# Top-two-of-four selection rewritten as direct win counts with one mask per member, with the Scalar and Vector schedules rearranged around it

A Trainium2 kernel in raw Bass, reviewed for correctness before it was run.

## The reference

~~~python
import numpy as np
import jax
import jax.numpy as jnp
def _softmax(x, axis=-1):
    return jax.nn.softmax(x, axis=axis)
def _gelu(x):
    return jax.nn.gelu(x, approximate=True)
def _silu(x):
    return jax.nn.silu(x)
def _sigmoid(x):
    return jax.nn.sigmoid(x)
def _layernorm(x, axis=-1, eps=1e-05):
    m = jnp.mean(x, axis=axis, keepdims=True)
    v = jnp.var(x, axis=axis, keepdims=True)
    return (x - m) / jnp.sqrt(v + eps)
def _scatter_add(tgt, idx, src, axis=0):
    return tgt.at[idx].add(src)
def _segment_sum(src, seg, n):
    return jax.ops.segment_sum(src, seg, n)
kernel_name = 'mk_adaln_ffn_d1_seqx_r8_c01dde'
def setup_inputs(seed: int=0):
    np.random.seed(seed)
    _w = jnp.asarray
    def _rec_inputs():
        import jax
        import jax.numpy as jnp
        _rk = jax.random.key(seed)
        x = -7.109e-05 + 0.9999 * jax.random.normal(jax.random.fold_in(_rk, 1), (32, 32, 256), jnp.float32)
        _lenS = 32 - jax.random.randint(jax.random.fold_in(_rk, 7), (32,), 0, max(1, 32 // 4) + 1, jnp.int32)
        _lenS2 = 32 - jax.random.randint(jax.random.fold_in(_rk, 8), (32,), 0, max(1, 32 // 4) + 1, jnp.int32)
        itok_B_1_198 = jax.random.randint(jax.random.fold_in(_rk, 11), (32,), 1, 199, jnp.int32)
        return (x, itok_B_1_198)
    x, itok_B_1_198 = _rec_inputs()
    def _L0_cond_setup():
        import jax, jax.numpy as jnp
        import numpy as np
        B, C, T = (128, 32, 256)
        S, D = (200, 32)
        key = jax.random.key(seed)
        k1, k2, k3 = jax.random.split(key, 3)
        x = jax.random.normal(k1, (B, C, T), dtype=jnp.float32)
        conditions = jax.random.randint(k2, (B,), 0, S, dtype=jnp.int64)
        weights = jax.random.normal(k3, (S, C, D), dtype=jnp.float32) / jnp.sqrt(jnp.float32(C))
        return {'x': x, 'conditions': conditions, 'weights': weights}
    _L0_cond_all = _L0_cond_setup()
    _L0_cond_in = {k: v for k, v in _L0_cond_all.items() if k in ('weights',)}
    del _L0_cond_all
    def _L0_ffn_setup():
        import jax, jax.numpy as jnp
        import numpy as np
        def _sparsify_2to4(h):
            B, S, I = h.shape
            g = h.reshape(B, S, I // 4, 4)
            a = jnp.abs(g)
            _, idx = jax.lax.top_k(a, 2)
            pos = jnp.arange(4)
            mask = (pos == idx[..., 0:1]) | (pos == idx[..., 1:2])
            return (g * mask.astype(g.dtype)).reshape(B, S, I)
        key = jax.random.key(seed)
        k1, k2, k3, k4 = jax.random.split(key, 4)
        B, S, H, I = (4, 256, 256, 1024)
        x = jax.random.normal(k1, (B, S, H), dtype=jnp.float32)
        w_gate = jax.random.normal(k2, (H, I), dtype=jnp.float32) / np.sqrt(H)
        w_up = jax.random.normal(k3, (H, I), dtype=jnp.float32) / np.sqrt(H)
        w_down = jax.random.normal(k4, (I, H), dtype=jnp.float32) / np.sqrt(I)
        return {'x': x, 'w_gate': w_gate, 'w_up': w_up, 'w_down': w_down}
    _L0_ffn_all = _L0_ffn_setup()
    _L0_ffn_in = {k: v for k, v in _L0_ffn_all.items() if k in ('w_gate', 'w_up', 'w_down')}
    del _L0_ffn_all
    return {'x': x, 'itok_B_1_198': itok_B_1_198, 'L0_cond_weights': _L0_cond_in['weights'], 'L0_ffn_w_gate': _L0_ffn_in['w_gate'], 'L0_ffn_w_up': _L0_ffn_in['w_up'], 'L0_ffn_w_down': _L0_ffn_in['w_down']}
def reference(x, itok_B_1_198, L0_cond_weights, L0_ffn_w_gate, L0_ffn_w_up, L0_ffn_w_down):
    import jax
    import jax.numpy as jnp
    def _L0_cond_ref(x, conditions, weights):
        import jax, jax.numpy as jnp
        import numpy as np
        B, C, T = (128, 32, 256)
        S, D = (200, 32)
        w = weights[conditions]
        return jnp.einsum('bct,bcd->bdt', x, w)
    def _L0_ffn_ref(x, w_gate, w_up, w_down):
        import jax, jax.numpy as jnp
        import numpy as np
        def _sparsify_2to4(h):
            B, S, I = h.shape
            g = h.reshape(B, S, I // 4, 4)
            a = jnp.abs(g)
            _, idx = jax.lax.top_k(a, 2)
            pos = jnp.arange(4)
            mask = (pos == idx[..., 0:1]) | (pos == idx[..., 1:2])
            return (g * mask.astype(g.dtype)).reshape(B, S, I)
        h = jax.nn.silu(jnp.einsum('bsh,hi->bsi', x, w_gate)) * jnp.einsum('bsh,hi->bsi', x, w_up)
        h_sparse = _sparsify_2to4(h)
        return jnp.einsum('bsi,ih->bsh', h_sparse, w_down)
    x = x + _L0_ffn_ref(_L0_cond_ref(x, itok_B_1_198, L0_cond_weights), L0_ffn_w_gate, L0_ffn_w_up, L0_ffn_w_down)
    return x
_drawn_inputs = setup_inputs
def setup_inputs(seed=0):
    import zlib
    import numpy as np
    out = dict(_drawn_inputs(seed))
    spreads = {}
    factors = {}
    for name, (base, spread) in spreads.items():
        noise = np.random.default_rng([zlib.crc32(name.encode()), seed]).standard_normal(out[name].shape)
        drawn = base * np.exp(spread * noise) if base else spread * noise
        out[name] = jnp.asarray(drawn.astype(out[name].dtype))
    for name, factor in factors.items():
        out[name] = (out[name] * factor).astype(out[name].dtype)
    return out
~~~

## The kernel before

This version passed the check below.

~~~python
import concourse.bass as bass
from concourse import mybir
from contextlib import ExitStack
def adaln_ffn(nc: bass.Bass, x: bass.AP, cond: bass.AP, cond_w: bass.AP, w_gate: bass.AP,
              w_up: bass.AP, w_down: bass.AP, out: bass.AP):
    f32 = mybir.dt.float32
    f32r = mybir.dt.float32r
    bf16 = mybir.dt.bfloat16
    i32 = mybir.dt.int32
    ALU = mybir.AluOpType
    ACT = mybir.ActivationFunctionType
    P = 128
    B, C, T = x.shape
    S, _, D = cond_w.shape
    I = w_gate.shape[1]
    NB = P // C
    NG = B // NB
    KT = T // P
    M = 4
    NQ = I // (M * P)
    NH = 2
    TH = B * D // NH
    GH = NG // NH
    UNITS = [(half, q) for half in range(NH) for q in range(NQ)]
    PAIRS = len(UNITS) * M
    RING = 3
    BANKS = 8
    WARM_START = 17
    LAST = len(UNITS) - 1
    SPLIT = [0, 2]
    DOWN_AFTER = {14: [0], 15: [1]}
    HI, LO = 0, 1
    EARLY = 1
    EARLY_UNITS = [0, LAST]
    x_v = x.rearrange("(g b) c t -> (b c) g t", b=NB)
    out_v = out.rearrange("(g b) c t -> (b c) g t", b=NB)
    gate_v = w_gate.rearrange("(k p) (q n) -> p k q n", p=P, q=NQ)
    up_v = w_up.rearrange("(k p) (q n) -> p k q n", p=P, q=NQ)
    down_v = w_down.rearrange("(q p j) h -> p q (j h)", q=NQ, j=M)
    table_v = cond_w.rearrange("s c d -> s (c d)")
    ctx = ExitStack()
    with ctx:
        def sb(name, shape, dt):
            return ctx.enter_context(nc.sbuf_tensor(name, shape, dt))
        def sem(name):
            return ctx.enter_context(nc.semaphore(name))
        x_sb = sb("x_sb", [P, NG, T], f32)
        cond_sb = sb("cond_sb", [B, 1], i32)
        raw_w = [sb("gate_raw", [P, NQ, KT, M * P], f32), sb("up_raw", [P, NQ, KT, M * P], f32)]
        down_raw = sb("down_raw", [P, NQ, M * T], f32)
        w_hl = [sb("gate_hl", [P, 2, NQ, KT, M, P], f32r), sb("up_hl", [P, 2, NQ, KT, M, P], f32r)]
        down_hl = sb("down_hl", [P, 2, M * T], f32r)
        h_hl = sb("h_hl", [P, len(SPLIT), 2, M, TH], f32r)
        y_hl = sb("y_hl", [P, 2, NH, KT, TH], f32r)
        warm = sb("warm", [P, TH], bf16)
        silu = sb("silu", [P, 3, TH], f32)
        h = sb("h", [P, len(UNITS), M, TH], f32)
        a = sb("a", [P, 2, M, TH], f32)
        mix_row = h[0:B, 1, 0:2].rearrange("b m t -> b (m t)")
        mix_c = h[0:C, 1, 2:4].rearrange("c m t -> c (m t)").rearrange("c (d b) -> c d b", b=B)
        mix_diag = a[:, 1, 0:2].rearrange("p m t -> p (m t)").rearrange(
            "p (g b d) -> p g b d", g=NG, b=NB)
        wins = sb("wins", [P, 3, 2, TH], bf16)
        far = sb("far", [P, 2, TH], bf16)
        score = sb("score", [P, 2, TH], bf16)
        near3 = sb("near3", [P, 2, TH], bf16)
        limit = sb("limit", [P, 2, 2, TH], bf16)
        bank = [ctx.enter_context(nc.psum_tensor(f"bank{i}", [P, TH], f32)) for i in range(BANKS)]
        cond_in = sem("cond_in")
        x_in = [sem(f"x_in{i}") for i in range(NH)]
        w_in = [[sem(f"gate_in{q}") for q in range(NQ)], [sem(f"up_in{q}") for q in range(NQ)]]
        down_in = sem("down_in")
        gather_sent = sem("gather_sent")
        mix_in = sem("mix_in")
        zero_done = sem("zero_done")
        diag_done = sem("diag_done")
        mixed = sem("mixed")
        y_hi = sem("y_hi")
        y_lo = sem("y_lo")
        w_hi = sem("w_hi")
        w_lo = sem("w_lo")
        pair_done = sem("pair_done")
        silu_done = sem("silu_done")
        h_done = sem("h_done")
        abs_done = sem("abs_done")
        chain = sem("chain")
        near_done = sem("near_done")
        near3_done = sem("near3_done")
        masked = sem("masked")
        down_done = sem("down_done")
        out_done = sem("out_done")
        down_hi = sem("down_hi")
        down_lo = sem("down_lo")
        h_hi = sem("h_hi")
        h_lo = sem("h_lo")
        warm_zero = sem("warm_zero")
        table_loaded = sem("table_loaded")
        stored = sem("stored")
        block = ctx.enter_context(nc.Block())
        def gate_bank(n):
            return bank[2 * (n % RING)]
        def up_bank(n):
            return bank[2 * (n % RING) + 1]
        def y_bank(k):
            return bank[2 * RING + k]
        def down_bank(g):
            return bank[2 * RING + g] if g < 2 else bank[2 * ((PAIRS - RING + g // 2 - 1) % RING) + g % 2]
        W_ORDER = [(q, w) for q in range(NQ) for w in range(2)]
        @block.sync
        def _(sp):
            sp.dma_start(cond_sb[:], cond.rearrange("(b one) -> b one", one=1)).then_inc(cond_in, 16)
            sp.wait_ge(gather_sent, 1)
            sp.dma_start(raw_w[1][:, 0], up_v[:, :, 0, :]).then_inc(w_in[1][0], 16)
            sp.dma_start(raw_w[0][:, 1], gate_v[:, :, 1, :]).then_inc(w_in[0][1], 16)
            sp.dma_start(raw_w[1][:, 1], up_v[:, :, 1, :]).then_inc(w_in[1][1], 16)
            sp.dma_start(x_sb[:, GH:NG, :], x_v[:, GH:NG, :]).then_inc(x_in[1], 16)
            sp.dma_start(down_raw[:], down_v).then_inc(down_in, 16)
            for g in range(NG):
                sp.wait_ge(out_done, g + 1)
                sp.dma_start(out_v[:, g, :], x_sb[:, g, :]).then_inc(stored, 16)
            sp.wait_ge(stored, 16 * NG)
        @block.gpsimd
        def _(pool):
            nc.gpsimd.memset(warm[:], 0.0).then_inc(warm_zero, 1)
            nc.gpsimd.memset(mix_diag, 0.0).then_inc(zero_done, 1)
            pool.wait_ge(cond_in, 16)
            nc.gpsimd.indirect_dma_start(
                out=mix_row, out_offset=None, in_=table_v,
                in_offset=bass.IndirectOffsetOnAxis(ap=cond_sb[:], axis=0),
                engine_sem=gather_sent,
            ).then_inc(mix_in, 16)
        @block.scalar
        def _(act):
            act.dma_start(x_sb[:, 0:GH, :], x_v[:, 0:GH, :]).then_inc(x_in[0], 16)
            if EARLY:
                act.dma_start(raw_w[0][:, 0, 0], gate_v[:, 0, 0, :]).then_inc(w_in[0][0], 16)
            act.wait_ge(gather_sent, 1)
            if EARLY:
                act.dma_start(raw_w[0][:, 0, 1], gate_v[:, 1, 0, :]).then_inc(w_in[0][0], 16)
            else:
                act.dma_start(raw_w[0][:, 0], gate_v[:, :, 0, :]).then_inc(w_in[0][0], 16)
            def high_weights(q, w):
                act.wait_ge(w_in[w][q], 32 if EARLY and (q,w)==(0,0) else 16)
                for k in range(KT):
                    nc.scalar.activation(w_hl[w][:, HI, q, k], raw_w[w][:, q, k].rearrange("p (g j) -> p j g", j=M),
                                         ACT.Copy).then_inc(w_hi, 1)
            def high_y(half):
                for k in range(KT):
                    act.wait_ge(mixed, KT * half + k + 1)
                    nc.scalar.activation(y_hl[:, HI, half, k], y_bank(k)[:], ACT.Copy).then_inc(y_hi, 1)
            def gate_silu(n):
                act.wait_ge(pair_done, n + 1)
                if n >= 3:
                    act.wait_ge(h_done, n - 2)
                nc.scalar.activation(silu[:, n % 3], gate_bank(n)[:], ACT.Silu).then_inc(silu_done, 1)
            def absolute(n):
                u, j = divmod(n, M)
                act.wait_ge(h_done, n + 1)
                if j == 0 and u >= 2:
                    act.wait_ge(masked, 2 * (u - 1))
                nc.scalar.activation(a[:, u % 2, j], h[:, u, j], ACT.Abs).then_inc(abs_done, 1)
            def high_down():
                act.wait_ge(down_in, 16)
                nc.scalar.activation(down_hl[:, HI], down_raw[:, 0], ACT.Copy).then_inc(down_hi, 1)
            def high_h(u, i):
                act.wait_ge(masked, 2 * u + i + 1)
                nc.scalar.activation(h_hl[:, SPLIT.index(u), HI, i::2], h[:, u, i::2],
                                     ACT.Copy).then_inc(h_hi, 1)
            def triple(u):
                act.wait_ge(near_done, u + 1 + sum(e <= u for e in EARLY_UNITS))
                nc.scalar.activation(near3[:], wins[:, 2], ACT.Copy, scale=3.0).then_inc(near3_done, 1)
            act.wait_ge(warm_zero, 1)
            nc.scalar.activation(silu[:, 0, 0:2], warm[:, 0:2], ACT.Silu).then_inc(table_loaded, 1)
            high_weights(0, 0)
            high_y(0)
            high_weights(0, 1)
            high_weights(1, 0)
            high_weights(1, 1)
            act.wait_ge(table_loaded, 1)
            for n in range(PAIRS):
                u, j = divmod(n, M)
                gate_silu(n)
                if u in EARLY_UNITS:
                    absolute(n)
                elif j >= 1:
                    absolute(n - 1)
                if j == 0 and u >= 1:
                    triple(u - 1)
                if n == 1:
                    high_y(1)
                elif n == 2:
                    high_down()
                if u - 1 in SPLIT and j >= 2:
                    high_h(u - 1, j - 2)
                if u not in EARLY_UNITS and j == M - 1:
                    absolute(n)
            triple(LAST)
        @block.vector
        def _(dve):
            steps = [0]
            def step(instruction):
                steps[0] += 1
                instruction.then_inc(chain, 1)
            def settle():
                dve.wait_ge(chain, steps[0])
            def diagonal():
                dve.wait_ge(mix_in, 16)
                step(nc.vector.transpose(mix_c, mix_row.rearrange("b (c d) -> b d c", c=C)))
                settle()
                dve.wait_ge(zero_done, 1)
                for b in range(NB):
                    last = nc.vector.tensor_copy(mix_diag[b * C:(b + 1) * C, :, b, :],
                                                 mix_c[:, :, b::NB].rearrange("c d g -> c g d"))
                    last.then_inc(diag_done, 1)
            def low_weights(q, w):
                dve.wait_ge(w_in[w][q], 32 if EARLY and (q,w)==(0,0) else 16)
                for k in range(KT):
                    dve.wait_ge(w_hi, KT * W_ORDER.index((q, w)) + k + 1)
                    nc.vector.tensor_tensor(w_hl[w][:, LO, q, k], raw_w[w][:, q, k].rearrange("p (g j) -> p j g", j=M),
                                            w_hl[w][:, HI, q, k].bitcast(f32), ALU.subtract).then_inc(w_lo, 1)
            def low_y(half):
                for k in range(KT):
                    dve.wait_ge(mixed, KT * half + k + 1)
                    dve.wait_ge(y_hi, KT * half + k + 1)
                    nc.vector.tensor_tensor(y_hl[:, LO, half, k], y_bank(k)[:],
                                            y_hl[:, HI, half, k].bitcast(f32), ALU.subtract).then_inc(y_lo, 1)
            def product(n):
                u, j = divmod(n, M)
                dve.wait_ge(silu_done, n + 1)
                nc.vector.tensor_tensor(h[:, u, j], up_bank(n)[:], silu[:, n % 3],
                                        ALU.mult).then_inc(h_done, 1)
            def compare_near(u):
                au = a[:, u % 2]
                dve.wait_ge(abs_done, M * (u + 1))
                dve.wait_ge(near3_done, u)
                nc.vector.tensor_tensor(wins[:, 2], au[:, 0::2], au[:, 1::2],
                                        ALU.is_ge).then_inc(near_done, 1)
            def compare_far(u, i):
                au = a[:, u % 2]
                settle()
                if i == 0:
                    step(nc.vector.tensor_tensor(wins[:, 0], au[:, 0:2], au[:, 2:4], ALU.is_ge))
                else:
                    step(nc.vector.tensor_tensor(wins[:, 1], au[:, 0:2], au[:, 3:1:-1], ALU.is_ge))
            def compare_early(u, j):
                au = a[:, u % 2]
                settle()
                if j == 2:
                    dve.wait_ge(abs_done, M * u + j)
                    if u > 0:
                        dve.wait_ge(near3_done, u)
                    nc.vector.tensor_tensor(wins[:, 2, 0], au[:, 0], au[:, 1], ALU.is_ge).then_inc(near_done, 1)
                dve.wait_ge(abs_done, M * u + j + 1)
                for i in (0, 1):
                    row, column = {(0, 2): (0, 0), (1, 3): (0, 1), (0, 3): (1, 0), (1, 2): (1, 1)}[i, j]
                    step(nc.vector.tensor_tensor(wins[:, row, column], au[:, i], au[:, j], ALU.is_ge))
                if j == 3:
                    nc.vector.tensor_tensor(wins[:, 2, 1], au[:, 2], au[:, 3], ALU.is_ge).then_inc(near_done, 1)
            def sum_up(u):
                settle()
                step(nc.vector.tensor_tensor(far[:], wins[:, 0], wins[:, 1], ALU.add))
                settle()
                step(nc.vector.tensor_tensor(score[:, 0], far[:, 0], far[:, 1], ALU.add))
                settle()
                step(nc.vector.tensor_scalar(score[:, 1], score[:, 0], -1.0, 4.0, ALU.mult, ALU.add))
            def tally(u):
                settle()
                dve.wait_ge(near3_done, u + 1)
                if u >= 1:
                    dve.wait_ge(masked, 2 * u)
                step(nc.vector.tensor_tensor(limit[:, 0], score[:], near3[:], ALU.add))
                step(nc.vector.tensor_tensor(limit[:, 1], score[:], near3[:], ALU.subtract))
            def mask(u, i):
                settle()
                nc.vector.scalar_tensor_tensor(h[:, u, i::2], limit[:, i], (4.0, 1.0)[i], h[:, u, i::2],
                                               ALU.is_ge, ALU.mult).then_inc(masked, 1)
            def low_down():
                dve.wait_ge(down_hi, 1)
                nc.vector.tensor_tensor(down_hl[:, LO], down_raw[:, 0], down_hl[:, HI].bitcast(f32),
                                        ALU.subtract).then_inc(down_lo, 1)
            def low_h(u, i):
                su = SPLIT.index(u)
                dve.wait_ge(masked, 2 * u + i + 1)
                dve.wait_ge(h_hi, 2 * su + i + 1)
                nc.vector.tensor_tensor(h_hl[:, su, LO, i::2], h[:, u, i::2],
                                        h_hl[:, su, HI, i::2].bitcast(f32), ALU.subtract).then_inc(h_lo, 1)
            def output(g):
                dve.wait_ge(down_done, g + 1)
                nc.vector.tensor_tensor(x_sb[:, g, :], down_bank(g)[:, 0:T], x_sb[:, g, :],
                                        ALU.add).then_inc(out_done, 1)
            diagonal()
            low_weights(0, 0)
            low_y(0)
            low_weights(0, 1)
            low_weights(1, 0)
            low_weights(1, 1)
            for n in range(PAIRS):
                u, j = divmod(n, M)
                product(n)
                if n == 1:
                    low_y(1)
                if u == 1:
                    if j == 0:
                        sum_up(0)
                        tally(0)
                    elif j == 1:
                        mask(0, 0)
                        mask(0, 1)
                elif u >= 2:
                    if j == 0:
                        compare_near(u - 1)
                        compare_far(u - 1, 0)
                        compare_far(u - 1, 1)
                    elif j == 1:
                        sum_up(u - 1)
                        tally(u - 1)
                        mask(u - 1, 0)
                    elif j == 2:
                        mask(u - 1, 1)
                if u - 1 in SPLIT and j >= 2:
                    low_h(u - 1, j - 2)
                if n == 3:
                    low_down()
                if u in EARLY_UNITS and j >= 2:
                    compare_early(u, j)
            sum_up(LAST)
            tally(LAST)
            mask(LAST, 0)
            mask(LAST, 1)
            for g in range(NG):
                output(g)
        @block.tensor
        def _(pe):
            def warm_up(times):
                for _ in range(times):
                    nc.tensor.matmul(bank[0][:], warm[:, 0:P], warm[:], start=True, stop=True)
            def mixing(half):
                pe.wait_ge(x_in[half], 16)
                if half > 0:
                    pe.wait_ge(y_lo, KT * half)
                pe.wait_ge(diag_done, NB)
                for k in range(KT):
                    for i in range(GH):
                        g = half * GH + i
                        last = nc.tensor.matmul(y_bank(k)[:, i * P:(i + 1) * P],
                                                x_sb[:, g, k * P:(k + 1) * P],
                                                mix_diag[:, g].rearrange("p b d -> p (b d)"),
                                                start=True, stop=True)
                    last.then_inc(mixed, 1)
            def split_product(dst, w, q, half, j):
                terms = [(s, m, k) for s, ms in ((HI, (HI, LO)), (LO, (HI,))) for k in range(KT) for m in ms]
                for i, (s, m, k) in enumerate(terms):
                    if half == 0 and j == 0:
                        pe.wait_ge(w_hi if s == HI else w_lo, KT * W_ORDER.index((q, w)) + k + 1)
                    if q == 0 and j == 0:
                        pe.wait_ge(y_hi if m == HI else y_lo, KT * half + k + 1)
                    last = nc.tensor.matmul(dst, w_hl[w][:, s, q, k, j], y_hl[:, m, half, k],
                                            start=i == 0, stop=i == len(terms) - 1)
                return last
            def gate_up(n):
                u, j = divmod(n, M)
                half, q = UNITS[u]
                if n >= RING:
                    pe.wait_ge(h_done, n - RING + 1)
                for w, dst in ((0, gate_bank(n)), (1, up_bank(n))):
                    last = split_product(dst[:], w, q, half, j)
                last.then_inc(pair_done, 1)
            def down(g, qs):
                half, i = divmod(g, GH)
                tokens = slice(i * P, (i + 1) * P)
                dst = down_bank(g)[:, 0:T]
                for q in qs:
                    u = half * NQ + q
                    if u in SPLIT:
                        assert q == 0
                        pe.wait_ge(h_lo, 2 * (SPLIT.index(u) + 1))
                        hs = h_hl[:, SPLIT.index(u)]
                    else:
                        pe.wait_ge(masked, 2 * (u + 1))
                    for j in range(M):
                        cols = slice(j * T, (j + 1) * T)
                        first, end = q == 0 and j == 0, q == NQ - 1 and j == M - 1
                        if u in SPLIT:
                            nc.tensor.matmul(dst, hs[:, HI, j, tokens], down_hl[:, HI, cols], start=first, stop=False)
                            nc.tensor.matmul(dst, hs[:, HI, j, tokens], down_hl[:, LO, cols], start=False, stop=False)
                            last = nc.tensor.matmul(dst, hs[:, LO, j, tokens], down_hl[:, HI, cols],
                                                    start=False, stop=end)
                        else:
                            last = nc.tensor.matmul(dst, h[:, u, j, tokens], down_raw[:, q, cols],
                                                    start=first, stop=end)
                if qs[-1] == NQ - 1:
                    last.then_inc(down_done, 1)
            pe.wait_ge(warm_zero, 1)
            warm_up(WARM_START)
            mixing(0)
            for n in range(PAIRS):
                if n == 2:
                    mixing(1)
                gate_up(n)
                for g in DOWN_AFTER.get(n, []):
                    if g == 0:
                        pe.wait_ge(down_in, 16)
                        pe.wait_ge(down_lo, 1)
                        pe.wait_ge(y_lo, KT * NH)
                    down(g, range(NQ))
            for g in (2, 3):
                pe.wait_ge(h_done, PAIRS - RING + 1)
                down(g, range(NQ))
            for q in range(NQ):
                for g in range(GH, NG):
                    if q == 0:
                        pe.wait_ge(h_done, PAIRS - RING + g // 2)
                    down(g, [q])
_INS = ["x", "itok_B_1_198", "L0_cond_weights", "L0_ffn_w_gate", "L0_ffn_w_up", "L0_ffn_w_down"]
def kernel(**inputs):
    import numpy as _np
    import concourse.bacc as _bacc
    from concourse import mybir as _mybir
    from concourse.bass_utils import run_bass_kernel_spmd as _run
    nc = _bacc.Bacc("TRN2", target_bir_lowering=False, num_devices=1)
    arrays, args = {}, []
    for name in _INS:
        array = _np.ascontiguousarray(inputs[name])
        arrays[f"in_{name}"] = array
        args.append(nc.dram_tensor(f"in_{name}", array.shape, _mybir.dt.from_np(array.dtype),
                                   kind="ExternalInput").ap())
    out = nc.dram_tensor("out", inputs["x"].shape, _mybir.dt.float32, kind="ExternalOutput").ap()
    adaln_ffn(nc, *args, out)
    result = _run(nc, [arrays], core_ids=[0])
    return result.results[0]["out"]
~~~

## The change

The change replaces the scaled-score selection, in which ScalarE tripled the near comparisons, with plain win counts held entirely on VectorE. `sums` gathers the four far comparisons, `count` adds or subtracts the near ones, and each of the four members is masked by its own threshold from `KEEPS`. This drops the ScalarE round trip and two semaphores. It also lets the high and low halves of the split `h` start as soon as two adjacent members are masked.

~~~diff
--- before.py
+++ after.py
@@ -30,9 +30,8 @@
     SPLIT = [0, 2]
     DOWN_AFTER = {14: [0], 15: [1]}
     HI, LO = 0, 1
     EARLY = 1
-    EARLY_UNITS = [0, LAST]
     x_v = x.rearrange("(g b) c t -> (b c) g t", b=NB)
     out_v = out.rearrange("(g b) c t -> (b c) g t", b=NB)
     gate_v = w_gate.rearrange("(k p) (q n) -> p k q n", p=P, q=NQ)
     up_v = w_up.rearrange("(k p) (q n) -> p k q n", p=P, q=NQ)
@@ -60,12 +59,10 @@
         mix_c = h[0:C, 1, 2:4].rearrange("c m t -> c (m t)").rearrange("c (d b) -> c d b", b=B)
         mix_diag = a[:, 1, 0:2].rearrange("p m t -> p (m t)").rearrange(
             "p (g b d) -> p g b d", g=NG, b=NB)
         wins = sb("wins", [P, 3, 2, TH], bf16)
-        far = sb("far", [P, 2, TH], bf16)
-        score = sb("score", [P, 2, TH], bf16)
-        near3 = sb("near3", [P, 2, TH], bf16)
-        limit = sb("limit", [P, 2, 2, TH], bf16)
+        sums = sb("sums", [P, 2, 2, TH], bf16)
+        count = sb("count", [P, 2, 2, TH], bf16)
         bank = [ctx.enter_context(nc.psum_tensor(f"bank{i}", [P, TH], f32)) for i in range(BANKS)]
         cond_in = sem("cond_in")
         x_in = [sem(f"x_in{i}") for i in range(NH)]
         w_in = [[sem(f"gate_in{q}") for q in range(NQ)], [sem(f"up_in{q}") for q in range(NQ)]]
@@ -83,10 +80,8 @@
         silu_done = sem("silu_done")
         h_done = sem("h_done")
         abs_done = sem("abs_done")
         chain = sem("chain")
-        near_done = sem("near_done")
-        near3_done = sem("near3_done")
         masked = sem("masked")
         down_done = sem("down_done")
         out_done = sem("out_done")
         down_hi = sem("down_hi")
@@ -156,20 +151,17 @@
             def absolute(n):
                 u, j = divmod(n, M)
                 act.wait_ge(h_done, n + 1)
                 if j == 0 and u >= 2:
-                    act.wait_ge(masked, 2 * (u - 1))
+                    act.wait_ge(masked, M * (u - 1))
                 nc.scalar.activation(a[:, u % 2, j], h[:, u, j], ACT.Abs).then_inc(abs_done, 1)
             def high_down():
                 act.wait_ge(down_in, 16)
                 nc.scalar.activation(down_hl[:, HI], down_raw[:, 0], ACT.Copy).then_inc(down_hi, 1)
-            def high_h(u, i):
-                act.wait_ge(masked, 2 * u + i + 1)
-                nc.scalar.activation(h_hl[:, SPLIT.index(u), HI, i::2], h[:, u, i::2],
+            def high_h(u, j):
+                act.wait_ge(masked, M * u + j + 2)
+                nc.scalar.activation(h_hl[:, SPLIT.index(u), HI, j:j + 2], h[:, u, j:j + 2],
                                      ACT.Copy).then_inc(h_hi, 1)
-            def triple(u):
-                act.wait_ge(near_done, u + 1 + sum(e <= u for e in EARLY_UNITS))
-                nc.scalar.activation(near3[:], wins[:, 2], ACT.Copy, scale=3.0).then_inc(near3_done, 1)
             act.wait_ge(warm_zero, 1)
             nc.scalar.activation(silu[:, 0, 0:2], warm[:, 0:2], ACT.Silu).then_inc(table_loaded, 1)
             high_weights(0, 0)
             high_y(0)
@@ -179,23 +171,27 @@
             act.wait_ge(table_loaded, 1)
             for n in range(PAIRS):
                 u, j = divmod(n, M)
                 gate_silu(n)
-                if u in EARLY_UNITS:
+                if u == 0:
                     absolute(n)
                 elif j >= 1:
                     absolute(n - 1)
-                if j == 0 and u >= 1:
-                    triple(u - 1)
                 if n == 1:
                     high_y(1)
-                elif n == 2:
                     high_down()
-                if u - 1 in SPLIT and j >= 2:
-                    high_h(u - 1, j - 2)
-                if u not in EARLY_UNITS and j == M - 1:
+                if u == 1 and j == 2:
+                    high_h(0, 0)
+                if u == 1 and j == 3:
+                    high_h(0, 2)
+                if j == M - 1 and u > 0:
+                    if u > 1 and u - 1 in SPLIT:
+                        high_h(u - 1, 0)
                     absolute(n)
-            triple(LAST)
+                elif j == 0 and u > 2 and u - 2 in SPLIT:
+                    high_h(u - 2, 2)
+            if LAST - 1 in SPLIT:
+                high_h(LAST - 1, 2)
         @block.vector
         def _(dve):
             steps = [0]
             def step(instruction):
@@ -228,63 +224,57 @@
                 u, j = divmod(n, M)
                 dve.wait_ge(silu_done, n + 1)
                 nc.vector.tensor_tensor(h[:, u, j], up_bank(n)[:], silu[:, n % 3],
                                         ALU.mult).then_inc(h_done, 1)
+            def compare_far(u):
+                au = a[:, u % 2]
+                dve.wait_ge(abs_done, M * (u + 1))
+                if u >= 1:
+                    settle()
+                step(nc.vector.tensor_tensor(wins[:, 0], au[:, 0:2], au[:, 2:4], ALU.is_ge))
+                step(nc.vector.tensor_tensor(wins[:, 1], au[:, 0:2], au[:, 3:1:-1], ALU.is_ge))
+            def compare_early(j):
+                slots = wins.rearrange("p w s t -> p (w s) t")
+                if j == 2:
+                    dve.wait_ge(abs_done, j)
+                    step(nc.vector.tensor_tensor(slots[:, 4], a[:, 0, 0], a[:, 0, 1], ALU.is_ge))
+                dve.wait_ge(abs_done, j + 1)
+                for i in (0, 1):
+                    slot = {(0, 2): 0, (1, 3): 1, (0, 3): 2, (1, 2): 3}[i, j]
+                    step(nc.vector.tensor_tensor(slots[:, slot], a[:, 0, i], a[:, 0, j], ALU.is_ge))
+                if j == 3:
+                    step(nc.vector.tensor_tensor(slots[:, 5], a[:, 0, 2], a[:, 0, 3], ALU.is_ge))
             def compare_near(u):
                 au = a[:, u % 2]
-                dve.wait_ge(abs_done, M * (u + 1))
-                dve.wait_ge(near3_done, u)
-                nc.vector.tensor_tensor(wins[:, 2], au[:, 0::2], au[:, 1::2],
-                                        ALU.is_ge).then_inc(near_done, 1)
-            def compare_far(u, i):
-                au = a[:, u % 2]
-                settle()
-                if i == 0:
-                    step(nc.vector.tensor_tensor(wins[:, 0], au[:, 0:2], au[:, 2:4], ALU.is_ge))
-                else:
-                    step(nc.vector.tensor_tensor(wins[:, 1], au[:, 0:2], au[:, 3:1:-1], ALU.is_ge))
-            def compare_early(u, j):
-                au = a[:, u % 2]
-                settle()
-                if j == 2:
-                    dve.wait_ge(abs_done, M * u + j)
-                    if u > 0:
-                        dve.wait_ge(near3_done, u)
-                    nc.vector.tensor_tensor(wins[:, 2, 0], au[:, 0], au[:, 1], ALU.is_ge).then_inc(near_done, 1)
-                dve.wait_ge(abs_done, M * u + j + 1)
-                for i in (0, 1):
-                    row, column = {(0, 2): (0, 0), (1, 3): (0, 1), (0, 3): (1, 0), (1, 2): (1, 1)}[i, j]
-                    step(nc.vector.tensor_tensor(wins[:, row, column], au[:, i], au[:, j], ALU.is_ge))
-                if j == 3:
-                    nc.vector.tensor_tensor(wins[:, 2, 1], au[:, 2], au[:, 3], ALU.is_ge).then_inc(near_done, 1)
+                step(nc.vector.tensor_tensor(wins[:, 2], au[:, 0::2], au[:, 1::2], ALU.is_ge))
             def sum_up(u):
                 settle()
-                step(nc.vector.tensor_tensor(far[:], wins[:, 0], wins[:, 1], ALU.add))
-                settle()
-                step(nc.vector.tensor_tensor(score[:, 0], far[:, 0], far[:, 1], ALU.add))
-                settle()
-                step(nc.vector.tensor_scalar(score[:, 1], score[:, 0], -1.0, 4.0, ALU.mult, ALU.add))
+                step(nc.vector.tensor_tensor(sums[:, 0], wins[:, 0], wins[:, 1], ALU.add))
+                step(nc.vector.tensor_tensor(sums[:, 1], wins[:, 1], wins[:, 0, ::-1], ALU.add))
             def tally(u):
                 settle()
-                dve.wait_ge(near3_done, u + 1)
                 if u >= 1:
-                    dve.wait_ge(masked, 2 * u)
-                step(nc.vector.tensor_tensor(limit[:, 0], score[:], near3[:], ALU.add))
-                step(nc.vector.tensor_tensor(limit[:, 1], score[:], near3[:], ALU.subtract))
-            def mask(u, i):
+                    dve.wait_ge(masked, M * u)
+                step(nc.vector.tensor_tensor(count[:, 0], sums[:, :, 0], wins[:, 2], ALU.add))
+                step(nc.vector.tensor_tensor(count[:, 1], sums[:, :, 1], wins[:, 2], ALU.subtract))
                 settle()
-                nc.vector.scalar_tensor_tensor(h[:, u, i::2], limit[:, i], (4.0, 1.0)[i], h[:, u, i::2],
-                                               ALU.is_ge, ALU.mult).then_inc(masked, 1)
+            KEEPS = [((0, 0), ALU.is_ge, 2.0), ((1, 0), ALU.is_ge, 1.0),
+                     ((1, 1), ALU.is_le, 0.0), ((0, 1), ALU.is_le, 1.0)]
+            def mask(u, members):
+                for j in members:
+                    (which, side), op, bound = KEEPS[j]
+                    nc.vector.scalar_tensor_tensor(h[:, u, j], count[:, which, side], bound, h[:, u, j],
+                                                   op, ALU.mult).then_inc(masked, 1)
             def low_down():
                 dve.wait_ge(down_hi, 1)
                 nc.vector.tensor_tensor(down_hl[:, LO], down_raw[:, 0], down_hl[:, HI].bitcast(f32),
                                         ALU.subtract).then_inc(down_lo, 1)
-            def low_h(u, i):
-                su = SPLIT.index(u)
-                dve.wait_ge(masked, 2 * u + i + 1)
-                dve.wait_ge(h_hi, 2 * su + i + 1)
-                nc.vector.tensor_tensor(h_hl[:, su, LO, i::2], h[:, u, i::2],
-                                        h_hl[:, su, HI, i::2].bitcast(f32), ALU.subtract).then_inc(h_lo, 1)
+            def low_h(u, j):
+                i = SPLIT.index(u)
+                dve.wait_ge(masked, M * u + j + 2)
+                dve.wait_ge(h_hi, (M * i + j) // 2 + 1)
+                nc.vector.tensor_tensor(h_hl[:, i, LO, j:j + 2], h[:, u, j:j + 2],
+                                        h_hl[:, i, HI, j:j + 2].bitcast(f32), ALU.subtract).then_inc(h_lo, 1)
             def output(g):
                 dve.wait_ge(down_done, g + 1)
                 nc.vector.tensor_tensor(x_sb[:, g, :], down_bank(g)[:, 0:T], x_sb[:, g, :],
                                         ALU.add).then_inc(out_done, 1)
@@ -298,36 +288,45 @@
                 u, j = divmod(n, M)
                 product(n)
                 if n == 1:
                     low_y(1)
-                if u == 1:
-                    if j == 0:
-                        sum_up(0)
-                        tally(0)
-                    elif j == 1:
-                        mask(0, 0)
-                        mask(0, 1)
-                elif u >= 2:
-                    if j == 0:
-                        compare_near(u - 1)
-                        compare_far(u - 1, 0)
-                        compare_far(u - 1, 1)
-                    elif j == 1:
+                elif n == 2:
+                    low_down()
+                    compare_early(2)
+                elif n == 3:
+                    compare_early(3)
+                if u >= 1 and j == 0:
+                    if u > 1:
+                        compare_far(u - 1)
+                    else:
                         sum_up(u - 1)
-                        tally(u - 1)
-                        mask(u - 1, 0)
-                    elif j == 2:
-                        mask(u - 1, 1)
-                if u - 1 in SPLIT and j >= 2:
-                    low_h(u - 1, j - 2)
-                if n == 3:
-                    low_down()
-                if u in EARLY_UNITS and j >= 2:
-                    compare_early(u, j)
+                    if u - 2 in SPLIT and u > 2:
+                        low_h(u - 2, 2)
+                elif u == 1 and j == 1:
+                    tally(0)
+                    mask(0, (0,1))
+                elif u == 1 and j == 2:
+                    mask(0, (2,3))
+                elif u == 1 and j == 3:
+                    low_h(0, 0)
+                    low_h(0, 2)
+                elif u >= 1 and j == 1:
+                    compare_near(u - 1)
+                    sum_up(u - 1)
+                elif u >= 1 and j == 2:
+                    tally(u - 1)
+                    mask(u - 1, (0, 1))
+                elif u >= 1 and j == 3:
+                    mask(u - 1, (2, 3))
+                    if u - 1 in SPLIT:
+                        low_h(u - 1, 0)
+            compare_far(LAST)
+            if LAST - 1 in SPLIT:
+                low_h(LAST - 1, 2)
+            compare_near(LAST)
             sum_up(LAST)
             tally(LAST)
-            mask(LAST, 0)
-            mask(LAST, 1)
+            mask(LAST, range(M))
             for g in range(NG):
                 output(g)
         @block.tensor
         def _(pe):
@@ -372,12 +371,12 @@
                 for q in qs:
                     u = half * NQ + q
                     if u in SPLIT:
                         assert q == 0
-                        pe.wait_ge(h_lo, 2 * (SPLIT.index(u) + 1))
+                        pe.wait_ge(h_lo, M // 2 * (SPLIT.index(u) + 1))
                         hs = h_hl[:, SPLIT.index(u)]
                     else:
-                        pe.wait_ge(masked, 2 * (u + 1))
+                        pe.wait_ge(masked, M * (u + 1))
                     for j in range(M):
                         cols = slice(j * T, (j + 1) * T)
                         first, end = q == 0 and j == 0, q == NQ - 1 and j == M - 1
                         if u in SPLIT:
~~~

## The check

The check is the build for the chip, then a run in the instruction-level simulator with its race detector on. The run must end, and the outputs must be finite and agree with the reference within bounds. The ways it can end:

A. it passes
B. a data race: two accesses to the same memory (SBUF, PSUM or DRAM) that nothing orders, a PSUM bank conflict among them
C. a semaphore race: a wait that different increments can meet, or an increment or clear that is not ordered with a wait and can change what the wait sees
D. deadlock or hang: instructions wait on each other for ever, whether the build finds the cycle, the simulator stops, or the run times out
E. NaN or inf turns up in an output or on the way
F. wrong values: finite, but they differ from the reference by more than the check allows
G. a read of memory that was never written or still holds another tile's data, or an access out of bounds
H. the build refuses the kernel: no space, an operand or instruction that the hardware rules do not allow, or a check of the builder such as low-precision accumulation
I. the chip stops the program with an error

## The review, before the run

**Selection arithmetic.** Write wij for a_i >= a_j with i < j.
- `wins[:,0]` is (w02, w13), `wins[:,1]` is (w03, w12) and `wins[:,2]` is (w01, w23). The slots in `compare_early` map to the same places, and all six are written before `sum_up(0)`.
- `sums[:,0]` is (w02+w03, w13+w12). `sums[:,1]` is (w03+w13, w12+w02).
- `count[:,0]` is therefore (w01+w02+w03, w03+w13+w23). `count[:,1]` is (w12+w13-w01, w02+w12-w23).
- Two wins out of three means >=2 for member 0, >=1 for member 1, <=0 for member 2 and <=1 for member 3. `KEEPS` holds exactly these, and ties go to the lower index as in `top_k`.
- Values lie between -1 and 3, so they are exact in bf16.

**VectorE against itself.** The Trainium skill's VectorE page says that program order alone does not make a read after a write safe, so every hop needs a wait.
- compare → `sum_up`: `settle()`. `sum_up` → `tally`: `settle()`. `tally` → `mask`: the closing `settle()`.
- Reuse of `wins` in `compare_far(u)` and `compare_near(u)` follows `tally(u-1)`, which has settled all readers.
- Reuse of `sums` is covered by that same closing settle.
- Reuse of `count` is covered by `dve.wait_ge(masked, M * u)`, since each unit adds four.
- `compare_early(2)` has no opening settle, but it makes the first writes to `wins`.

**`a` slots.** `absolute(8)` waits `masked` >= 4 and `absolute(12)` waits >= 8. Each implies that the comparisons of two units earlier were settled. `absolute(4)` overwrites `mix_diag`; it waits `h_done` >= 5, which follows `gate_up(4)` and so `mixing(1)`.

**`h` in place.** A mask writes `h[:, u, j]` only after `abs_done` >= 4(u+1), in `compare_far` or at the end of `compare_early(3)`. ACT has then finished reading, and the product is ordered through `h_done`.

**Split halves.**
- `high_h` runs as (0,0), (0,2), (2,0), (2,2). Its `masked` waits are 2, 4, 10 and 12, met by VectorE at n=5, 6, 14 and 15.
- The `low_h` waits on `h_hi` are 1, 2, 3 and 4, in that order.
- PE waits `h_lo` 2 and 4, and `masked` 8 and 16. The totals are exactly 4 and 16.

**Deadlock.**
- At n=7 ACT does `absolute(6)`, `high_h(0,2)`, `absolute(7)`. VectorE does `mask(0,(2,3))` at n=6, then `product(7)`, then both `low_h` calls. Nothing is circular.
- At n=15 `high_h(2,0)` needs `masked` 10, reached at VectorE n=14. `low_h(2,0)` then needs `h_hi` 3, which ACT issues before `absolute(15)`.
- `compare_far(3)` needs `abs_done` 16, and `high_h(2,2)` follows on ACT without needing anything later.
- `high_down` now sits at n=1, before `gate_silu(2)`, and `low_down` after `product(2)`. They wait only on the load and on each other in order.
- `down(0)` after pair 14 needs `masked` 8 (n=11), `h_lo` 2 (n=7) and `down_lo` 1 (n=2).

**PSUM.** Bank assignment, `h_done` guards and accumulation groups are unchanged. The new selection code touches SBUF only.

**Semaphores.** `masked`, `h_lo` and `chain` are raised only by VectorE, and `h_hi` and `abs_done` only by ACT. Every threshold names one ordered increment.

**Build.** The new buffers take 8 KiB per partition against 10 KiB before. No removed name (`EARLY_UNITS`, `near3`, `limit`) is still used. All Vector operands of the new selection code start at partition 0, and each operand has at most two free dimensions.

**Least trust.** Two new spellings deserve it: `wins.rearrange(...)`, called on the tensor handle instead of on a slice, and `wins[:, 0, ::-1]`, a reversed slice with open ends. The earlier code used only `3:1:-1` and rearranged slices. Both describe legal patterns: a contiguous merge, and a step of -TH over two rows. `ALU.is_le` is new here as well.

Chances: A 86%, B 3%, C 1%, D 2%, E 1%, F 2%, G 1%, H 4%, I 0%.

Forecast: A.

## The result

The version passed the check.

## Why

**Selection numbers.** `wins[:,0]` holds (w02, w13), `wins[:,1]` holds (w03, w12) and `wins[:,2]` holds (w01, w23).
- The plain and the reversed sum give `count[:,0]` = (w01+w02+w03, w03+w13+w23) and `count[:,1]` = (w12+w13-w01, w02+w12-w23).
- "At least two wins" becomes >=2, >=1, <=0 and <=1 for members 0 to 3, which is what `KEEPS` says, with the (which, side) pairs in the right places.
- `compare_early` fills the same cells through `slots`.
- All values are integers from -1 to 3, exact in bf16.
- Swapping the last two entries of `KEEPS` would keep the wrong members without any race.

**From `count` to the masks.** The old `mask` opened with `settle()`. The new one has none, because `tally` now ends with it. Both masks of members 0 and 1 are issued right after that line, and those of members 2 and 3 come later still. Without the closing `settle()`, nothing would order the write of `count` before the first mask reads it.

**In-place masking.** A mask overwrites `h[:, u, j]`, which ScalarE reads for `Abs`. `compare_far` waits `abs_done` for M * (u + 1), and `compare_early(3)` waits for 4, both before any mask of that unit.

**The rescaled `masked` counts.** Each unit now adds four, sixteen in all. TensorE waits `pe.wait_ge(masked, M * (u + 1))`, which is 8 for unit 1 and 16 for unit 3. Had it stayed at `2 * (u + 1)`, unit 3 would have waited for 8, already met by unit 1's masks. The `h_lo` wait of 4 does not help there, since `low_h(LAST - 1, 2)` stands before the masks of unit 3. The matmuls could then have read `h[:, 3]` unmasked.

**The split halves.** `high_h(u, j)` reads members j and j+1 and waits for `M * u + j + 2`: 2, 4, 10 and 12. An offset of 1 would have let it read a member whose mask was still in flight. `low_h` waits `h_hi` for 1, 2, 3 and 4, the order in which ScalarE raises it. The branches for `u > 2 and u - 2 in SPLIT` are never taken with `SPLIT = [0, 2]`, because only u = 3 passes and unit 1 is not split.

**No cycle at the end.** At n = 15 ScalarE does `gate_silu(15)`, `absolute(14)`, `high_h(2, 0)`, `absolute(15)`, then after the loop `high_h(2, 2)`. VectorE has raised `masked` to 10 at n = 14. At n = 15 it does `product(15)`, the masks to 12 and `low_h(2, 0)`, then `compare_far(3)` and `low_h(2, 2)`. Each wait of one engine names something the other issues earlier or independently. Had `low_h(LAST - 1, 2)` been put before the masks of members 2 and 3, VectorE would have waited for `masked` 12, which only it could raise.

**What the evidence does not settle.** There is one passing run of the whole version and none with a wait left out, so the slips above are reasoned from the code (not run). Some waits may be spare: `absolute(12)` is also ordered through `h_done` and the chain waits. The gain in speed is not shown.

## On a chip

The pass does not show how the selection behaves on silicon where two magnitudes nearly tie: a slightly different `Silu` could change which member is kept. That effect on this kernel is an inference, not run. Timing on the chip is likewise not shown.

## The review in hindsight

The forecast was right. Two steps carried most of it, beside the list of waits of VectorE against itself. One was writing out all four counts against `KEEPS`, which settled the values. The other was matching the increments ("The totals are exactly 4 and 16") against the TensorE waits, together with the n=7 and n=15 walk through both engines, which settled the order between engines and deadlock.

Small flaws are real but harmless. The review says a mask is safe because `abs_done` is reached "at the end of `compare_early(3)`". The wait `dve.wait_ge(abs_done, j + 1)` actually stands before that function's far comparisons. It also never says that the `u - 2 in SPLIT` branches are dead with these constants, so its order of `high_h` calls is right without that step being shown.

The spellings it trusted least, `wins.rearrange(...)` on the handle and `wins[:, 0, ::-1]`, were called legal patterns, with no earlier line of the kernel that uses them. The pass shows that the build takes them.

## What to carry to other kernels

When a change alters how many increments a unit of work gives, recompute every wait on that semaphore on every engine, with the numbers for each unit. When a wait moves from a reader to the end of the writer, check that every reader still comes after it, since the Trainium skill's page "VectorE: DVE Perf Modes" says that program order on VectorE does not make a read after a write safe. When a selection is rewritten as counts, derive each member's threshold by hand, ties included.
